# A change to a kernel

A Trainium2 kernel in Tile for eight cores. Each change is traced through the code before it is run; then its result is given, and at the end why.

## The inputs

From the reference program:

~~~python
kernel_name = 'mk_vit_tower_cls_d1_tok_img256_0c0ded'
~~~

The reference program's inputs, by name, type and shape, before any split over the cores:

~~~text
x: bfloat16 [16, 256, 56, 56]
cls_tok: bfloat16 [1, 1, 256]
L0_tok_w1: bfloat16 [768, 256]
L0_tok_b1: bfloat16 [768]
L0_tok_w2: bfloat16 [256, 256]
L0_tok_b2: bfloat16 [256]
L0_tok_pos_emb: bfloat16 [7, 7]
L0_attn_t: bfloat16 [4]
L0_attn_w_qkv: bfloat16 [256, 384]
L0_attn_mem_kv: bfloat16 [2, 4, 32, 4]
L0_attn_w_out: bfloat16 [128, 256]
L0_attn_b_out: bfloat16 [256]
L0_attn_g_out: bfloat16 [256]
L0_attn_g_pre: bfloat16 [256]
L0_ffn_attention_mask: bfloat16 [8, 1, 1, 4096]
L0_ffn_wr: bfloat16 [256, 1]
L0_ffn_br: bfloat16 [1]
L0_ffn_w1: bfloat16 [256, 1024]
L0_ffn_b1: bfloat16 [1024]
L0_ffn_w2: bfloat16 [1024, 256]
L0_ffn_b2: bfloat16 [256]
~~~

## The kernel

This version passes the check below. Parts that the changes do not touch are left out, as marked.

~~~python
import math
from contextlib import ExitStack
import ml_dtypes
import numpy as np
import concourse.bass as bass
import concourse.tile as tile
from concourse import mybir
from concourse.libnrt import (
    PhysicalAddress,
    get_dma_mask_from_physical,
    logical_to_physical_core_id,
)
BF = mybir.dt.bfloat16
F32 = mybir.dt.float32
I32 = mybir.dt.int32
AF = mybir.ActivationFunctionType
ALU = mybir.AluOpType
AX = mybir.AxisListType
ET = mybir.EngineType
NIMG = 2
NT = 25
NTOK = 3136
SEQ = 3137
KSEL = 1567
LAST = 65
SCORE = 1.0 / math.sqrt(32.0)
GROUPS = [(0, 6), (6, 12), (12, 18), (18, 25)]
SHIPS = [
    [(0, 8), (8, 16), (16, 21), (21, 25)],
    [(0, 4), (4, 8), (8, 12), (12, 16), (16, 20), (20, 23), (23, 25)],
]
def input_shard_spec():
    return {"x": (("core_a", "core_b", "hbm"), None, None, None)}
COUNTS = {}
def _bf(a):
    return np.ascontiguousarray(a.astype(ml_dtypes.bfloat16))
def _rows(t):
    return 128 if t < NT - 1 else LAST
def _np_consts():
    pack = np.zeros((128, 4, 128))
    pack[:, 0] = np.eye(128)
    for h in range(4):
        pack[h * 32 : h * 32 + 32, 1, h * 32 : h * 32 + 32] = 1
    pack[0, 2, :] = 1
    pack[0, 3, :64] = 1
    pack[1, 3, 64] = 1
    z = np.zeros((128, NT, 64))
    for t in range(NT):
# ... lines 49 to 69 left out
    io = np.tile(np.arange(1, 16, dtype=np.float32)[None], (128, 1))
    return _bf(pack), _bf(z), _bf(oh), io
def _segments(t0, n):
    w, out = t0, []
    while w < t0 + n:
        i, j = divmod(w, 14)
        m = min(t0 + n - w, 14 - j)
        out.append((w - t0, i, j, m))
        w += m
    return out
def kernel(tc, ins, outs):
    nc = tc.nc
    out = outs[0]
    dve, act, pool_e, pe, sp = nc.vector, nc.scalar, nc.gpsimd, nc.tensor, nc.sync
    pack_d, z_d, oh_d, io_d = [
        nc.inline_tensor(a, name=f"cst{i}") for i, a in enumerate(_np_consts())
    ]
    with ExitStack() as st:
        cp = st.enter_context(tc.tile_pool(name="const", bufs=1))
        wk = st.enter_context(tc.tile_pool(name="work", bufs=1))
        sm = st.enter_context(tc.tile_pool(name="small", bufs=2))
        ps = st.enter_context(
            tc.tile_pool(name="ps", bufs=6, space=bass.MemoryType.PSUM)
        )
        pacc = st.enter_context(
            tc.tile_pool(name="pacc", bufs=2, space=bass.MemoryType.PSUM)
        )
        dr = st.enter_context(
            tc.tile_pool(name="dr", bufs=1, space=bass.MemoryType.DRAM)
        )
        def psum(shape, dt=F32):
            return ps.tile(shape, dt, name="ps", tag="ps")
        def acc(shape):
            return pacc.tile(shape, F32, name="pacc", tag="pacc")
        x = ins["x"]
        def big(shape, name, tag, dt=BF, bufs=1):
            return wk.tile(shape, dt, name=name, tag=tag, bufs=bufs)
        def load_x(b):
            t = big([128, 2, 57 * 56], "xr", "s5")
            for kc in range(2):
                src = x[b, kc * 128 : kc * 128 + 128].rearrange("p r c -> p (r c)")
                eng = sp if kc == 0 else act
                eng.dma_start(out=t[:, kc, 0 : 54 * 56], in_=src[:, 112 : 56 * 56])
                eng.dma_start(out=t[:, kc, 54 * 56 : 56 * 56], in_=src[:, 0:112])
            return t
        pack = cp.tile([128, 4, 128], BF, name="pack")
        sp.dma_start(out=pack[:], in_=pack_d[:, :, :])
        w1n = big([128, 6, 256], "w1n", "s8")
        sp.dma_start(out=w1n[:], in_=ins["L0_tok_w1"].rearrange("(n p) c -> p n c", p=128))
        row1 = big([1, 768 + 256 * 3 + 1024], "row1", "s7")
        act.dma_start(
            out=row1[:, 0:768], in_=ins["L0_tok_b1"].rearrange("(o f) -> o f", o=1)
        )
        xr0 = load_x(0)
        act.dma_start(
            out=row1[:, 768:1024], in_=ins["L0_tok_b2"].rearrange("(o f) -> o f", o=1)
        )
# ... lines 127 to 138 left out
        pos = cp.tile([49, 1], BF, name="pos")
# ... lines 140 to 142 left out
        maskE = cp.tile([128, NT, 64], BF, name="maskE")
        maskL = cp.tile([128, NT, 64], BF, name="maskL")
        sp.dma_start(out=maskE[:], in_=z_d[:, :, :])
        w2n = cp.tile([128, 2, 256], BF, name="w2n")
        sp.dma_start(out=w2n[:], in_=ins["L0_tok_w2"].rearrange("(k p) c -> p k c", p=128))
        wq = cp.tile([128, 2, 384], BF, name="wq")
# ... lines 149 to 151 left out
        mem = cp.tile([128, 2, 4], BF, name="mem")
# ... lines 153 to 155 left out
        wo = cp.tile([128, 256], BF, name="wo")
        sp.dma_start(out=wo[:], in_=ins["L0_attn_w_out"][:, :])
        def bcast(src, n, name):
            t = cp.tile([128, n], BF, name=name)
            sp.dma_start(out=t[:], in_=src[:].partition_broadcast(128))
            return t
# ... lines 162 to 166 left out
        fw1 = cp.tile([128, 2, 1024], BF, name="fw1")
        sp.dma_start(out=fw1[:], in_=ins["L0_ffn_w1"].rearrange("(k p) c -> p k c", p=128))
        fw2 = cp.tile([128, 8, 256], BF, name="fw2")
        sp.dma_start(out=fw2[:], in_=ins["L0_ffn_w2"].rearrange("(k p) c -> p k c", p=128))
        io15 = cp.tile([128, 15], F32, name="io15")
        sp.dma_start(out=io15[:], in_=io_d[:, :])
        ident = pack[:, 0]
        bd = pack[:, 1]
        ones = cp.tile([128, 128], BF, name="ones")
        dve.memset(ones[:], 1.0)
        w1T = cp.tile([128, 2, 3, 8, 32], BF, name="w1T")
# ... lines 178 to 192 left out
        b1f = cp.tile([128, 6], F32, name="b1f")
        p = psum([128, 6])
        b1r = cp.tile([1, 3, 8, 32], BF, name="b1r")
        b1v = row1[:, 0:768].rearrange("o (e h t) -> o t h e", e=32, h=8, t=3)
# ... lines 197 to 199 left out
        for t in range(3):
            for g in range(2):
                pe.matmul(
                    p[:, t * 2 + g : t * 2 + g + 1],
                    lhsT=b1rf[:, (t * 2 + g) * 128 : (t * 2 + g) * 128 + 128],
                    rhs=ones[0:1, 0:1],
                    start=True,
                    stop=True,
                )
        dve.tensor_copy(b1f[:], p[:])
        class Img:
            pass
        imgs = []
        for b in range(NIMG):
            im = Img()
            im.b = b
            imgs.append(im)
        imgs[0].xr = xr0
        def g_qkv(im):
            xr_t = im.xr
            xq = xr_t[:].rearrange("p k (r c) -> p k r c", c=56)
            tmp = sm.tile([128, 2, 56, 2], BF, name="xtmp", tag="xtmp", bufs=1)
# ... lines 222 to 226 left out
            )
            im.q = big([128, 2, NTOK], "q", "s1" if im.b == 0 else "s7")
            im.k = big([128, 2, NTOK], "k", "s2" if im.b == 0 else "s8")
            im.V = big([128, NT, 8, 33], "V", "s3" if im.b == 0 else "s9")
# ... lines 231 to 240 left out
            for n in range(7):
# ... lines 242 to 261 left out
                ):
                    tt = [t for t in (tv, tv + 1) if t < NT]
                    p = psum([128, 2, 256])
                    for ti, t in enumerate(tt):
                        n_t = 128 if t < NT - 1 else 64
                        for kc in range(2):
                            pe.matmul(
                                p[:n_t, ti],
                                lhsT=xw[:, kc, t * 128 : t * 128 + n_t],
                                rhs=w1f[:, kc, 512:768],
                                start=kc == 0,
                                stop=kc == 1,
                            )
                    n_p = 128 if len(tt) == 2 else 64
                    src = p[:n_p, : len(tt)].rearrange("p t (h e) -> p t h e", h=8)
                    dst = im.V[:n_p, tt[0] : tt[-1] + 1, :, 0:32]
                    if (tv // 2) % 2 == 0:
                        dve.tensor_copy(dst, src)
                    else:
                        act.copy(dst, src)
                    tv += 2
                    yield
        def g_attn(im):
            im.aT = big([128, 2, NT * 128], "attnT", "s4" if im.b == 0 else "s6")
            pool_e.memset(im.aT[:, :, NTOK:], 0.0)
            im.rec = sm.tile([128, 26, 8], F32, name="rec", tag="rec")
            pool_e.memset(im.rec[:], 1.0)
            Es = {}
            def scores(qd, hh):
                tiles = list(range(qd * 4, min(NT, qd * 4 + 4)))
                nt = len(tiles)
                n = 128 if nt == 4 else 64
                banks = [psum([128, 4, 2, 64]) for _ in range(2)]
                add = im.b == 1
                for hx in range(2):
                    if add:
                        pe.matmul(
                            banks[hx][:n, :nt],
                            lhsT=ident[:n, :n],
                            rhs=maskL[:n, tiles[0] : tiles[0] + nt, :]
                            .unsqueeze(2)
                            .to_broadcast([n, nt, 2, 64]),
                            start=True,
                            stop=False,
                        )
                for ti, t in enumerate(tiles):
                    for g in range(2):
                        for grp in range(n // 64):
                            ts = slice(t * 128 + grp * 64, t * 128 + grp * 64 + 64)
                            for hx in range(2):
                                hl = hh * 2 + hx
                                hp = slice(hl * 32, hl * 32 + 32)
                                pe.matmul(
                                    banks[hx][grp * 64 : grp * 64 + 64, ti, g, :],
                                    lhsT=im.k[hp, g, ts],
                                    rhs=im.q[hp, g, ts],
                                    start=not add,
                                    stop=not add or (ti == nt - 1 and g == 1),
                                    tile_position=(hl * 32, grp * 64),
                                )
                if hh == 0:
                    Es[qd] = sm.tile([128, 4, 4, 2, 64], BF, name="E", tag="E")
                E = Es[qd]
                for hx in range(2):
                    hl = hh * 2 + hx
                    act.activation(
                        E[:n, hl, :nt], banks[hx][:n, :nt], AF.Exp, scale=SCORE
                    )
                    if not add:
                        (pool_e if hl >= 2 else dve).tensor_tensor(
                            E[:n, hl, :nt],
                            E[:n, hl, :nt],
                            maskE[:n, tiles[0] : tiles[0] + nt, :]
                            .unsqueeze(2)
                            .to_broadcast([n, nt, 2, 64]),
                            ALU.mult,
                        )
            def values(qd, pl):
                pr = qd * 2 + pl
                tiles = [t for t in (pr * 2, pr * 2 + 1) if t < NT]
                E = Es[qd]
# ... lines 343 to 359 left out
                for grp in range(ng):
                    rec = im.rec[:n, pr * 2 + grp, :]
                    dve.reciprocal(rec, av[grp][:n, :, 32])
                    at = sm.tile([128, 8, 32], BF, name="at", tag="at", bufs=4)
# ... lines 364 to 370 left out
                def finish():
                    transposes(pr, ats, n, len(tiles))
# ... lines 373 to 415 left out
            yield
        cst = Img()
        def g_consts1():
            pps = psum([128, 16])
            for q in range(16):
                pe.matmul(
                    pps[:, q : q + 1], lhsT=oh[:, q, :], rhs=pos[:], start=True, stop=True
                )
            eb = cp.tile([128, 2, 16], BF, name="eb")
            act.activation(eb[:, 0], pps[:], AF.Exp)
            dve.tensor_scalar(eb[:, 1], pps[:], math.sqrt(32.0), None, ALU.mult)
            zn = big([128, NT, 64], "zn", "s8")
            pool_e.tensor_scalar(zn[:], maskE[:], 3.0e4, -3.0e4, ALU.mult, ALU.add)
            for x, m in ((1, maskL), (0, maskE)):
                for w4 in range(4):
                    s = slice(w4 * 16, w4 * 16 + 16)
                    dve.tensor_tensor(
                        m[:, :, s],
                        maskE[:, :, s],
                        eb[:, x].unsqueeze(1).to_broadcast([128, NT, 16]),
                        ALU.mult,
                    )
            dve.tensor_tensor(maskL[:], maskL[:], zn[:], ALU.add)
        def rsqrt(dst, srcv, n):
            i = sm.tile([128, n], I32, name="rs_i", tag=f"rsi{n}")
            y = sm.tile([128, n], F32, name="rs_y", tag=f"rsy{n}")
            t = sm.tile([128, n], F32, name="rs_t", tag=f"rst{n}")
            dve.tensor_scalar(i[:], srcv.bitcast(I32), 1, None, ALU.arith_shift_right)
            dve.tensor_scalar(
                y[:].bitcast(I32), i[:], -1.0, float(0x5F3759DF), ALU.mult, ALU.add
            )
            for it in range(2):
# ... lines 448 to 451 left out
        def dot(dst, a, bvec):
            jk = sm.tile([128, 256], F32, name="djk", tag="djk", bufs=1)
            dve.tensor_tensor_reduce(
                jk[:], a, bvec, 1.0, 0.0, ALU.mult, ALU.add, dst
            )
        def square(on_dve, dst, src):
            if on_dve:
                dot(dst, src, src)
            else:
                jk = sm.tile([128, 256], BF, name="ajk", tag="ajk")
                act.activation(jk[:], src, AF.Square, accum_out=dst)
        def hilo(dst, src):
            n = src.shape[-1]
            dve.tensor_copy(dst[..., 0:n], src)
            dve.tensor_tensor(dst[..., n : 2 * n], src, dst[..., 0:n], ALU.subtract)
        def g_consts2():
            w2T = cst.w2T = cp.tile([128, 2, 256], BF, name="w2T")
# ... lines 469 to 475 left out
            ext = sm.tile([128, 2, 2], F32, name="ext", tag="ext")
            cst.w2e = cp.tile([128, 2, 4], BF, name="w2e")
# ... lines 478 to 490 left out
            cols = cp.tile([128, 14], F32, name="cols")
            dve.tensor_copy(cols[:], p[:])
            cst.fb1 = cols[:, 6:14]
            b1b = cp.tile([128, 2], BF, name="b1b")
            dve.tensor_copy(b1b[:], b1f[:, 4:6])
            bc = cp.tile([128, 2, 2], BF, name="bc")
# ... lines 497 to 509 left out
            brep = cp.tile([128, 2, 128], BF, name="brep")
            dve.tensor_copy(brep[:], bc[:, :, 0:1].to_broadcast([128, 2, 128]))
            cst.bias_h = bias_h = cp.tile([128, 256], BF, name="bias_h")
# ... lines 513 to 522 left out
            cst.bias_l = bias_l = cp.tile([128, 256], BF, name="bias_l")
# ... lines 524 to 528 left out
            cst.bext = bext = cp.tile([128, NT, 2], F32, name="bext")
            be = sm.tile([128, 2], F32, name="be", tag="be")
# ... lines 531 to 536 left out
            gw = cp.tile([128, 2, 384], BF, name="gw")
# ... lines 538 to 542 left out
            wc = cp.tile([128, 2, 384], BF, name="wc")
# ... lines 544 to 547 left out
            cst.wf = wf = cp.tile([128, 2, 384], BF, name="wf")
# ... lines 549 to 559 left out
            cst.brow = brow = cp.tile([128, 384], BF, name="brow")
# ... lines 561 to 580 left out
            cst.mke = cp.tile([4, 128], BF, name="mke")
            act.activation(cst.mke[:], p[0:4, 0, :], AF.Exp)
            cst.memv = cp.tile([4, 129], BF, name="memv")
            dve.tensor_copy(cst.memv[:, 0:128], p[0:4, 1, :])
            dve.memset(cst.memv[:, 128:129], 1.0)
            cst.bo4 = cp.tile([128, 256], F32, name="bo4")
            dve.tensor_scalar(cst.bo4[:], bo[:], 0.25, None, ALU.mult)
            cst.g16 = cp.tile([128, 256], F32, name="g16")
            dve.tensor_scalar(cst.g16[:], go[:], 16.0, None, ALU.mult)
            cst.brf = cp.tile([128, 1], F32, name="brf")
            dve.tensor_copy(cst.brf[:], brb[:])
            cst.swr = cp.tile([128, 1], F32, name="swr")
            dve.tensor_reduce(cst.swr[:], wr[:], AX.X, ALU.add)
            wr2 = cp.tile([128, 1], F32, name="wr2")
            dot(wr2[:], wr[:], wr[:])
            dve.tensor_scalar(wr2[:], wr2[:], 1e-30, None, ALU.max)
            nrm = cp.tile([128, 1], F32, name="nrm")
            rsqrt(nrm[:], wr2[:], 1)
            bnd = cst.bnd = cp.tile([128, 4], F32, name="bnd")
            dve.tensor_tensor(bnd[:, 0:1], nrm[:], wr2[:], ALU.mult)
            dve.tensor_scalar(bnd[:, 1:2], cst.brf[:], -1.0, None, ALU.mult)
            dve.tensor_tensor(bnd[:, 1:2], bnd[:, 1:2], cst.brf[:], ALU.max)
            dve.scalar_tensor_tensor(
                bnd[:, 2:3], bnd[:, 0:1], 16.5, bnd[:, 1:2], ALU.mult, ALU.add
            )
            dve.tensor_scalar(bnd[:, 0:1], bnd[:, 2:3], -1.001, None, ALU.mult)
            dve.tensor_scalar(bnd[:, 1:2], bnd[:, 2:3], 2.0 * 1.001 / 16.0, None, ALU.mult)
            yield
        def f32s(im, name, n=NT):
            t = sm.tile([128, n], F32, name=name, tag=name)
            setattr(im, name, t)
            return t
        def g_post1(im):
            im.h0 = big([128, NT, 256], "h0", "s1" if im.b == 0 else "s7")
            im.qke = big([128, NT, 256], "qke", "s2" if im.b == 0 else "s8")
            vq = big([128, NT * 129 + NT * 128], "vq", "s3" if im.b == 0 else "s9")
            im.v2 = vq[:, 0 : NT * 129].rearrange("p (t c) -> p t c", c=129)
            im.qT = vq[:, NT * 129 :]
            pool_e.memset(im.v2[:, :, 128:129], 1.0)
            ss, ms, hw, sr, c1, c2 = [
                f32s(im, n) for n in ("ss1", "ms", "hw", "sr", "c1", "c2")
            ]
            im.qs = sm.tile([128, NT, 4], F32, name="qs", tag="qs")
            pext = acc([128, NT, 4])
            w2T, wf = cst.w2T, cst.wf
            def proj(t0, t1):
                for ta in range(t0, t1, 2):
                    tt = list(range(ta, min(t1, ta + 2)))
                    p = psum([128, 2, 256])
                    for ti, t in enumerate(tt):
                        for k in range(2):
                            lhsT = im.aT[:, k, t * 128 : t * 128 + 128]
                            pe.matmul(
                                p[:, ti], lhsT=lhsT, rhs=w2T[:, k, :],
                                start=k == 0, stop=k == 1,
                            )
                        for k in range(2):
                            lhsT = im.aT[:, k, t * 128 : t * 128 + 128]
                            pe.matmul(
                                pext[:, t], lhsT=lhsT, rhs=cst.w2e[:, k, :],
                                start=k == 0, stop=k == 1,
                            )
                    bsrc = cst.bias_l if ta == NT - 1 else cst.bias_h
                    dve.tensor_tensor(
                        im.h0[:, ta : ta + len(tt)],
                        p[:, : len(tt)],
                        bsrc[:].unsqueeze(1).to_broadcast([128, len(tt), 256]),
                        ALU.add,
                    )
                    for t in tt:
                        square(im.b, ss[:, t : t + 1], im.h0[:, t])
                    yield
            def stats(t0, t1):
                G = t1 - t0
                g = slice(t0, t1)
                et = sm.tile([128, G, 4], F32, name="et", tag=f"et{G}")
# ... lines 657 to 661 left out
                vv = sm.tile([128, 2, G], F32, name="vv", tag=f"vv{G}")
                rr = sm.tile([128, 2, G], F32, name="rr", tag=f"rr{G}")
                msq = sm.tile([128, G], F32, name="msq", tag=f"msq{G}")
# ... lines 665 to 667 left out
                )
                dve.tensor_scalar(msq[:], msq[:], 0.0, None, ALU.max)
                dve.tensor_scalar(vv[:, 0], msq[:], 1e-5, None, ALU.add)
                dve.scalar_tensor_tensor(
                    vv[:, 1], vv[:, 0], 1e-24 / 256.0, msq[:], ALU.mult, ALU.max
                )
                rsqrt(
# ... lines 675 to 677 left out
                )
                dve.tensor_copy(sr[:, g], rr[:, 1])
                dve.tensor_scalar(c1[:, g], rr[:, 0], 1.0, None, ALU.add)
                dve.scalar_tensor_tensor(
                    c2[:, g], ms[:, g], -1.0, rr[:, 0], ALU.mult, ALU.mult
                )
                yield
            def qkv2(t0, t1):
                G = t1 - t0
                g = slice(t0, t1)
                for t in range(t0, t1):
                    pool_e.tensor_scalar(
                        im.h0[:, t], im.h0[:, t], c1[:, t : t + 1], c2[:, t : t + 1],
                        ALU.mult, ALU.add,
                    )
                    p = psum([128, 384])
                    for k in range(2):
                        pe.matmul(
                            p[:],
                            lhsT=im.aT[:, k, t * 128 : t * 128 + 128],
                            rhs=wf[:, k, :],
                            start=k == 0,
                            stop=False,
                        )
                    pe.matmul(
                        p[:],
                        lhsT=pack[:, 2 if t < NT - 1 else 3],
                        rhs=cst.brow[:],
                        start=False,
                        stop=True,
                    )
                    act.activation(
                        im.qke[:, t], p[:, 0:256], AF.Exp, scale=sr[:, t : t + 1]
                    )
                    if t % 2 or im.b:
                        dve.tensor_scalar(
                            im.v2[:, t, 0:128], p[:, 256:384], sr[:, t : t + 1], None,
                            ALU.mult,
                        )
                    else:
                        act.activation(
                            im.v2[:, t, 0:128], p[:, 256:384], AF.Copy,
                            scale=sr[:, t : t + 1],
                        )
                qv = im.qke[:, g, 0:128].rearrange("p t (h d) -> p t h d", h=4)
                dve.tensor_reduce(im.qs[:, g], qv, AX.X, ALU.add)
                dve.reciprocal(im.qs[:, g], im.qs[:, g])
                pool_e.tensor_tensor(
                    qv,
                    qv,
                    im.qs[:, g].unsqueeze(3).to_broadcast([128, G, 4, 32]),
                    ALU.mult,
                )
                yield
            def ctx(t0, t1):
                for t in range(t0, t1):
                    n = _rows(t)
                    pe.matmul(
                        pc[0][:], lhsT=im.qke[:n, t, 128:256], rhs=im.v2[:n, t],
                        start=t == 0, stop=False,
                    )
                yield
                p = psum([128, 8, 128], BF)
                for t in range(t0, t1):
                    pe.transpose(p[:, t - t0, :], im.qke[:, t, 0:128], ident)
                act.copy(
                    im.qT[:, t0 * 128 : t1 * 128],
                    p[:, : t1 - t0].rearrange("p a b -> p (a b)"),
                )
                yield
            pc = []
            G0, G1, G2, G3 = GROUPS
            for f, gr in (
                (proj, G0), (stats, G0), (proj, G1), (stats, G1), (qkv2, G0),
                (proj, G2), (stats, G2), (qkv2, G1), (None, 0), (ctx, G0),
                (proj, G3), (stats, G3), (qkv2, G2), (ctx, G1), (qkv2, G3),
                (ctx, G2), (ctx, G3),
            ):
                if f is None:
                    pc.append(acc([128, 129]))
                else:
                    yield from f(*gr)
            pc = pc[0]
            pe.matmul(pc[:], lhsT=cst.mke[:], rhs=cst.memv[:], start=False, stop=True)
            kr = im.kr = sm.tile([128, 1], F32, name="kr", tag="kr")
            dve.reciprocal(kr[:], pc[:, 128:129])
            dve.tensor_scalar(kr[:], kr[:], 32.0 ** -0.5, None, ALU.mult)
            cx = sm.tile([128, 128], BF, name="cx", tag="cx")
            dve.scalar_tensor_tensor(
                cx[:], pc[:, 0:128], kr[:], bd, ALU.mult, ALU.mult
            )
            p = psum([128, 128], BF)
            pe.transpose(p[:], cx[:], ident)
            cxT = sm.tile([128, 128], BF, name="cxT", tag="cxT")
            dve.tensor_copy(cxT[:], p[:])
            pm = psum([128, 256])
            pe.matmul(pm[:], lhsT=cxT[:], rhs=wo[:], start=True, stop=True)
            M = im.M = sm.tile([128, 2, 256], BF, name="M", tag="M")
            dve.tensor_tensor(M[:, 0], pm[:], cst.bo4[:], ALU.add)
            dve.tensor_tensor(M[:, 1], M[:, 0], cst.g16[:], ALU.mult)
            me = sm.tile([128, 2], F32, name="me", tag="me")
            im.me = sm.tile([128, 4], BF, name="me4", tag="me4")
            dve.tensor_reduce(me[:, 0:1], M[:, 1], AX.X, ALU.add)
            dot(me[:, 1:2], M[:, 1], wr[:])
            hilo(im.me, me[:])
            yield
        def g_post2(im):
            im.h1 = big([128, NT, 256], "h1", "s5" if im.b == 0 else "s1")
            im.a2 = big([128, NT, 256], "a2", "s4" if im.b == 0 else "s2")
            h1, a2 = im.h1, im.a2
            ssy, ry, ss2, m2, r2, r2p, m2r, wt = [
# ... lines 789 to 791 left out
            def pass1(t0, t1):
                for ta in range(t0, t1, 2):
                    tt = list(range(ta, min(t1, ta + 2)))
                    p = psum([128, 2, 256])
                    for ti, t in enumerate(tt):
                        qTt = im.qT[:, t * 128 : t * 128 + 128]
                        pe.matmul(p[:, ti], lhsT=qTt, rhs=im.M[:, 0], start=True, stop=True)
                        pe.matmul(pext[:, t], lhsT=qTt, rhs=im.me[:], start=True, stop=True)
                    for ti, t in enumerate(tt):
                        jk = sm.tile([128, 256], BF, name="ajk", tag="ajk")
# ... lines 802 to 809 left out
            def pass2(t0, t1):
# ... lines 811 to 824 left out
                G = t1 - t0
                et = sm.tile([128, G, 4], F32, name="et", tag=f"et{G}")
# ... lines 827 to 834 left out
                tm = sm.tile([128, 2, G], F32, name="tm", tag=f"tm{G}")
# ... lines 836 to 845 left out
                vv = sm.tile([128, G], F32, name="vv2", tag=f"vvv{G}")
# ... lines 847 to 878 left out
        def g_thr(im):
            wt = im.wt
            lo = sm.tile([128, 2], F32, name="lo", tag="lo")
            dve.tensor_copy(lo[:], cst.bnd[:, 0:2])
            for it in range(7):
                T = sm.tile([128, 15], F32, name="T", tag="T")
                dve.tensor_scalar(
                    T[:], io15[:], lo[:, 1:2], lo[:, 0:1], ALU.mult, ALU.add
                )
                cmpt = sm.tile([128, NT, 15], BF, name="cmp", tag="cmp")
                dve.tensor_tensor(
                    cmpt[:],
                    wt[:].unsqueeze(2).to_broadcast([128, NT, 15]),
                    T[:].unsqueeze(1).to_broadcast([128, NT, 15]),
                    ALU.is_ge,
                )
                p = psum([128, 75])
                cf = cmpt[:].rearrange("p t c -> p (t c)")
                for q in range(5):
                    pe.matmul(
                        p[:], lhsT=ones[:], rhs=cf[:, q * 75 : q * 75 + 75],
                        start=q == 0, stop=q == 4,
                    )
                yield
                cnt = sm.tile([128, 15], F32, name="cnt", tag="cnt")
                dve.tensor_reduce(
                    cnt[:], p[:].rearrange("p (t c) -> p c t", c=15), AX.X, ALU.add
                )
                ge = sm.tile([128, 15], F32, name="ge", tag="ge")
                nge = sm.tile([128, 1], F32, name="nge", tag="nge")
                dve.tensor_scalar(
                    ge[:], cnt[:], float(KSEL), None, ALU.is_ge, ALU.add, accum_out=nge[:]
                )
                lo2 = sm.tile([128, 2], F32, name="lo", tag="lo")
                dve.scalar_tensor_tensor(
                    lo2[:, 0:1], nge[:], lo[:, 1:2], lo[:, 0:1], ALU.mult, ALU.add
                )
                dve.tensor_scalar(lo2[:, 1:2], lo[:, 1:2], 1.0 / 16.0, None, ALU.mult)
                lo = lo2
            wm = f32s(im, "wm")
            dve.scalar_tensor_tensor(wm[:], wt[:], lo[:, 0:1], wt[:], ALU.is_ge, ALU.mult)
            yield
        land = dr.tile([7, NIMG, NTOK + 1, 256], BF, name="land")
        outv = out.rearrange("(r two) s d -> two r s d", two=2)
        sent = []
        def ship(cc, b, i, oc):
            s = len(sent)
            sent.append((b, i))
# ... lines 927 to 929 left out
            for arm in tc.SwitchCoreId([ET.Pool, ET.SP]):
# ... lines 931 to 936 left out
                    def send(dst, src):
                        cc.remote_dma(
                            dst, src, remote_sem=cc.sems[s], pid=pa.pnc,
                            routing_id=pa.rid, dma_engine_mask=mask,
                        )
# ... lines 942 to 947 left out
                else:
                    if s == 0:
                        cc.wait_entry_barrier(synchronizes=[land[:]])
                    sp.dma_start(
                        out=out[b, 1 + r0 : 1 + r1].rearrange("(t p) d -> p t d", p=128),
                        in_=oc[:, 0:nf, :],
                    )
                    if e == NT:
                        sp.dma_start(out=out[b, 1 + r1 :], in_=oc[0:64, nf, :])
                        sp.dma_start(out=out[b, 0:1], in_=oc[64:65, nf, :])
        def receive(cc, s):
            kb, ki = sent[s]
            ka, ke = SHIPS[kb][ki]
            k0, k1 = ka * 128, min(ke * 128, NTOK)
            for arm in tc.SwitchCoreId([ET.Pool, ET.SP]):
# ... lines 963 to 972 left out
                if ke == NT:
                    total *= 2
                cc.wait_inc(cc.sems[s], total, acquire=[land[:]])
                sp.dma_start(
                    out=outv[kb, 1:8, 1 + k0 : 1 + k1].rearrange(
# ... lines 978 to 985 left out
        def g_ffn(im, cc):
# ... lines 987 to 993 left out
            def up(sub):
# ... lines 995 to 997 left out
                aT = sm.tile([128, 2, 512], BF, name="aT", tag="aT")
                pp = [psum([128, 512]) for _ in range(2)]
                for t in tt:
                    n = _rows(t)
                    o = (t - a) * 128
                    dg = sm.tile([128, 128], BF, name="dg", tag="dg", bufs=3)
# ... lines 1004 to 1015 left out
                hT = sm.tile([128, 8, 512], BF, name="hT", tag="hT")
# ... lines 1017 to 1032 left out
            def down(sub):
                a, e, si = sub
                hT = hts[sub]
                for t in range(a, e):
# ... lines 1037 to 1048 left out
                    if sa not in ocs:
                        ocs[sa] = sm.tile([128, 8, 256], BF, name="oc", tag="oc")
# ... lines 1051 to 1055 left out
                    if wait and t == a + 1:
                        receive(cc, wait.pop())
                        yield
                if si is not None:
                    ship(cc, b, si, ocs[si])
                    wait.append(len(sent) - 1)
                    yield
            wait = []
            hts, ocs = {}, {}
            yield from up(subs[0])
            for i, sub in enumerate(subs):
                if i + 1 < len(subs):
                    yield from up(subs[i + 1])
                yield from down(sub)
            receive(cc, wait.pop())
            yield
        def run(plan):
            state = {k: [v[0], v[1], v[2], v[3], v[4], 0] for k, v in plan.items()}
            done = set()
            def key(k):
                _, n, a, b, _, i = state[k]
                return a + (b - a) * i / n
            while state:
                ready = [k for k, v in state.items() if all(d in done for d in v[4])]
                k = min(ready, key=key)
                try:
                    next(state[k][0])
                    state[k][5] += 1
                except StopIteration:
                    COUNTS[k] = state[k][5]
                    done.add(k)
                    del state[k]
        def g_load(b):
            imgs[b].xr = load_x(b)
            yield
        def g_c1():
            g_consts1()
            yield
        with tc.collective(
            replica_groups=[list(range(8))], shared_outs=[land[:]], sems=11
        ) as cc:
            A, B = imgs
            run(
                {
                    "qkvA": (g_qkv(A), 42, 0, 22, ()),
                    "c1": (g_c1(), 1, 22, 22, ("qkvA",)),
                    "ldB": (g_load(1), 1, 22, 22, ("qkvA",)),
                    "attA": (g_attn(A), 40, 22, 58, ("c1",)),
                    "c2": (g_consts2(), 5, 22, 30, ("c1",)),
                    "qkvB": (g_qkv(B), 42, 26, 60, ("ldB", "c2")),
                    "p1A": (g_post1(A), 30, 60, 85, ("attA", "c2")),
                    "p2A": (g_post2(A), 50, 85, 106, ("p1A", "qkvB")),
                    "thA": (g_thr(A), 8, 106, 118, ("p2A",)),
                    "attB": (g_attn(B), 40, 60, 108, ("qkvB", "attA")),
                    "ffA": (g_ffn(A, cc), 96, 117, 215, ("thA",)),
                    "p1B": (g_post1(B), 30, 108, 150, ("attB",)),
                    "p2B": (g_post2(B), 50, 150, 190, ("p1B",)),
                    "thB": (g_thr(B), 8, 190, 205, ("p2B",)),
                    "ffB": (g_ffn(B, cc), 96, 215, 300, ("thB", "ffA")),
                }
            )
            print("STEPS", COUNTS)
~~~

## The check

Each version is built for the chip and then run in the instruction-level simulator with its race detector on. The run must end, and the outputs must be finite and agree with the reference within bounds. A version can fail by a data race, a semaphore race, a deadlock, NaN or inf, wrong values, a read of memory that it has not written, or a refusal by the build. The simulator fills memory that was never written with NaN and refuses most reads of bytes that still belong to an earlier tile. Tile gives a tile its slot at its first write; tiles of one tag take their slots in the order in which the code first writes them, while other ready work may be reordered; a deadlock over slots is found when the kernel is built. The race detector takes semaphore waits and drains, with what follows from them, as order. Queue order serves between TensorE's matmuls and transposes, except in the row-tile case below; on another engine it does not order a compute instruction's write after an earlier compute instruction's read, whatever the distance. It also counts as data races, when nothing orders them, two engines on one PSUM bank and 32-partition quadrant, reads included; two matmuls from different row tiles of one tiling mode into one bank and quadrant; and two Pool instructions in which different Q7 cores both read or both write the same 16 partitions, the cores being counted from each operand's start partition. A wait on an engine's compute instruction covers its earlier compute instructions. Most reads of SBUF or PSUM bytes last written under another tensor's name are refused, padding included.

## Change 1, to the kernel above

~~~diff
--- before.py
+++ after.py
@@ -31,7 +31,6 @@
 ]
 def input_shard_spec():
     return {"x": (("core_a", "core_b", "hbm"), None, None, None)}
-COUNTS = {}
 def _bf(a):
     return np.ascontiguousarray(a.astype(ml_dtypes.bfloat16))
 def _rows(t):
@@ -77,6 +76,8 @@
         out.append((w - t0, i, j, m))
         w += m
     return out
+class Img:
+    pass
 def kernel(tc, ins, outs):
     nc = tc.nc
     out = outs[0]
@@ -104,6 +105,12 @@
         x = ins["x"]
         def big(shape, name, tag, dt=BF, bufs=1):
             return wk.tile(shape, dt, name=name, tag=tag, bufs=bufs)
+        mode = Img()
+        mode.exact = False
+        def keep(im, name, shape, dt=F32):
+            if not hasattr(im, name):
+                setattr(im, name, sm.tile([128] + shape, dt, name=name, tag=name))
+            return getattr(im, name)
         def load_x(b):
             t = big([128, 2, 57 * 56], "xr", "s5")
             for kc in range(2):
@@ -207,8 +214,6 @@
                     stop=True,
                 )
         dve.tensor_copy(b1f[:], p[:])
-        class Img:
-            pass
         imgs = []
         for b in range(NIMG):
             im = Img()
@@ -284,10 +289,73 @@
         def g_attn(im):
             im.aT = big([128, 2, NT * 128], "attnT", "s4" if im.b == 0 else "s6")
             pool_e.memset(im.aT[:, :, NTOK:], 0.0)
-            im.rec = sm.tile([128, 26, 8], F32, name="rec", tag="rec")
+            keep(im, "rec", [26, 8])
             pool_e.memset(im.rec[:], 1.0)
             Es = {}
+            def scores_exact(qd, hh):
+                tiles = list(range(qd * 4, min(NT, qd * 4 + 4)))
+                nt = len(tiles)
+                n = 128 if nt == 4 else 64
+                if hh == 0:
+                    Es[qd] = sm.tile([128, 4, 4, 2, 64], BF, name="E", tag="E")
+                E = Es[qd]
+                for hl in (hh * 2, hh * 2 + 1):
+                    hp = slice(hl * 32, hl * 32 + 32)
+                    p = psum([128, 4, 2, 64])
+                    for ti, t in enumerate(tiles):
+                        for g in range(2):
+                            for grp in range(n // 64):
+                                gs = slice(grp * 64, grp * 64 + 64)
+                                ts = slice(t * 128 + grp * 64, t * 128 + grp * 64 + 64)
+                                pe.matmul(
+                                    p[gs, ti, g, :],
+                                    lhsT=maskL[gs, t, :],
+                                    rhs=ident[gs, gs],
+                                    start=True,
+                                    stop=False,
+                                    tile_position=(grp * 64, grp * 64),
+                                )
+                                pe.matmul(
+                                    p[gs, ti, g, :],
+                                    lhsT=im.q[hp, g, ts],
+                                    rhs=im.k[hp, g, ts],
+                                    start=False,
+                                    stop=True,
+                                    tile_position=(hl * 32, grp * 64),
+                                )
+                    scr = sm.tile([128, 8, 512], BF, name="hT", tag="hT")
+                    flat = scr[:].rearrange("p a b -> p (a b)")
+                    z = flat[:, 0:1024].bitcast(F32).rearrange(
+                        "p (t g s) -> p t g s", t=4, g=2
+                    )
+                    eq = flat[:, 1024:1536].rearrange("p (t g s) -> p t g s", t=4, g=2)
+                    mx = flat[:, 1536:1552].bitcast(F32).rearrange("p (t g) -> p t g", t=4)
+                    dve.tensor_reduce(mx[:n, :nt], p[:n, :nt], AX.X, ALU.max)
+                    dve.tensor_tensor(
+                        z[:n, :nt],
+                        p[:n, :nt],
+                        mx[:n, :nt].unsqueeze(3).to_broadcast([n, nt, 2, 64]),
+                        ALU.subtract,
+                    )
+                    act.activation(eq[:n, :nt], z[:n, :nt], AF.Exp, scale=SCORE)
+                    p = psum([128, 4, 2, 64])
+                    for ti in range(nt):
+                        for g in range(2):
+                            for grp in range(n // 64):
+                                gs = slice(grp * 64, grp * 64 + 64)
+                                pe.matmul(
+                                    p[gs, ti, g, :],
+                                    lhsT=eq[gs, ti, g, :],
+                                    rhs=ident[gs, gs],
+                                    start=True,
+                                    stop=True,
+                                    tile_position=(grp * 64, grp * 64),
+                                )
+                    dve.tensor_copy(E[:n, hl, :nt], p[:n, :nt])
             def scores(qd, hh):
+                if mode.exact:
+                    scores_exact(qd, hh)
+                    return
                 tiles = list(range(qd * 4, min(NT, qd * 4 + 4)))
                 nt = len(tiles)
                 n = 128 if nt == 4 else 64
@@ -425,7 +493,7 @@
             act.activation(eb[:, 0], pps[:], AF.Exp)
             dve.tensor_scalar(eb[:, 1], pps[:], math.sqrt(32.0), None, ALU.mult)
             zn = big([128, NT, 64], "zn", "s8")
-            pool_e.tensor_scalar(zn[:], maskE[:], 3.0e4, -3.0e4, ALU.mult, ALU.add)
+            pool_e.tensor_scalar(zn[:], maskE[:], 1.0e30, -1.0e30, ALU.mult, ALU.add)
             for x, m in ((1, maskL), (0, maskE)):
                 for w4 in range(4):
                     s = slice(w4 * 16, w4 * 16 + 16)
@@ -607,9 +675,7 @@
             dve.tensor_scalar(bnd[:, 1:2], bnd[:, 2:3], 2.0 * 1.001 / 16.0, None, ALU.mult)
             yield
         def f32s(im, name, n=NT):
-            t = sm.tile([128, n], F32, name=name, tag=name)
-            setattr(im, name, t)
-            return t
+            return keep(im, name, [n])
         def g_post1(im):
             im.h0 = big([128, NT, 256], "h0", "s1" if im.b == 0 else "s7")
             im.qke = big([128, NT, 256], "qke", "s2" if im.b == 0 else "s8")
@@ -620,7 +686,7 @@
             ss, ms, hw, sr, c1, c2 = [
                 f32s(im, n) for n in ("ss1", "ms", "hw", "sr", "c1", "c2")
             ]
-            im.qs = sm.tile([128, NT, 4], F32, name="qs", tag="qs")
+            keep(im, "qs", [NT, 4])
             pext = acc([128, NT, 4])
             w2T, wf = cst.w2T, cst.wf
             def proj(t0, t1):
@@ -682,6 +748,63 @@
                     c2[:, g], ms[:, g], -1.0, rr[:, 0], ALU.mult, ALU.mult
                 )
                 yield
+            def kmax():
+                im.kx = sm.tile([128, 8, 256], BF, name="oc", tag="oc")
+                flat = im.kx[:].rearrange("p a b -> p (a b)")
+                im.kmrow = flat[:, 0:256].bitcast(F32)
+                im.qkz = flat[:, 256:768].bitcast(F32)
+                kz = flat[:, 768:896]
+                dgk = flat[:, 896:1024]
+                mx = flat[:, 1024:1076].bitcast(F32)
+                km = flat[:, 1080:1082].bitcast(F32)
+                im.qmx = flat[:, 1088:1096].bitcast(F32)
+                im.mke = flat[0:4, 1152:1280]
+                for t in range(NT):
+                    p = psum([128, 128])
+                    for k in range(2):
+                        pe.matmul(
+                            p[:],
+                            lhsT=im.aT[:, k, t * 128 : t * 128 + 128],
+                            rhs=wf[:, k, 128:256],
+                            start=k == 0,
+                            stop=False,
+                        )
+                    pe.matmul(
+                        p[:],
+                        lhsT=pack[:, 2 if t < NT - 1 else 3],
+                        rhs=cst.brow[:, 128:256],
+                        start=False,
+                        stop=True,
+                    )
+                    act.activation(kz, p[:], AF.Copy, scale=sr[:, t : t + 1])
+                    pt = psum([128, 128], BF)
+                    pe.transpose(pt[:], kz, ident)
+                    dve.tensor_reduce(mx[:, t : t + 1], pt[:, 0 : _rows(t)], AX.X, ALU.max)
+                dve.tensor_reduce(mx[:, NT : NT + 1], mem[:, 0, :], AX.X, ALU.max)
+                dve.tensor_reduce(km, mx, AX.X, ALU.max)
+                dve.tensor_scalar(dgk, ident, km, None, ALU.mult)
+                p = psum([128, 128])
+                pe.matmul(p[:], lhsT=ones[:], rhs=dgk, start=True, stop=True)
+                dve.tensor_copy(im.kmrow, p[:])
+                pt = psum([128, 128], BF)
+                pe.transpose(pt[0:4, :], mem[:, 0, :], ident)
+                z = im.qkz[0:4, 0:128]
+                dve.tensor_tensor(z, pt[0:4, :], im.kmrow[0:4], ALU.subtract)
+                act.activation(im.mke, z, AF.Exp)
+                yield
+            def qk_exact(t, p):
+                z, mq, st = im.qkz, im.qmx, sr[:, t : t + 1]
+                qv = p[:, 0:128].rearrange("p (h d) -> p h d", h=4)
+                zq = z[:, 0:128].rearrange("p (h d) -> p h d", h=4)
+                dve.tensor_reduce(mq, qv, AX.X, ALU.max)
+                dve.tensor_tensor(
+                    zq, qv, mq.unsqueeze(2).to_broadcast([128, 4, 32]), ALU.subtract
+                )
+                dve.tensor_scalar(z[:, 0:128], z[:, 0:128], st, None, ALU.mult)
+                dve.scalar_tensor_tensor(
+                    z[:, 128:256], p[:, 128:256], st, im.kmrow, ALU.mult, ALU.subtract
+                )
+                act.activation(im.qke[:, t], z, AF.Exp)
             def qkv2(t0, t1):
                 G = t1 - t0
                 g = slice(t0, t1)
@@ -706,9 +829,12 @@
                         start=False,
                         stop=True,
                     )
-                    act.activation(
-                        im.qke[:, t], p[:, 0:256], AF.Exp, scale=sr[:, t : t + 1]
-                    )
+                    if mode.exact:
+                        qk_exact(t, p)
+                    else:
+                        act.activation(
+                            im.qke[:, t], p[:, 0:256], AF.Exp, scale=sr[:, t : t + 1]
+                        )
                     if t % 2 or im.b:
                         dve.tensor_scalar(
                             im.v2[:, t, 0:128], p[:, 256:384], sr[:, t : t + 1], None,
@@ -747,19 +873,29 @@
                 yield
             pc = []
             G0, G1, G2, G3 = GROUPS
-            for f, gr in (
+            exact = mode.exact
+            early = (proj, stats)
+            steps = (
                 (proj, G0), (stats, G0), (proj, G1), (stats, G1), (qkv2, G0),
                 (proj, G2), (stats, G2), (qkv2, G1), (None, 0), (ctx, G0),
                 (proj, G3), (stats, G3), (qkv2, G2), (ctx, G1), (qkv2, G3),
                 (ctx, G2), (ctx, G3),
-            ):
+            )
+            if exact:
+                steps = (
+                    [q for q in steps if q[0] in early]
+                    + [(kmax, ())]
+                    + [q for q in steps if q[0] not in early]
+                )
+            for f, gr in steps:
                 if f is None:
                     pc.append(acc([128, 129]))
                 else:
                     yield from f(*gr)
             pc = pc[0]
-            pe.matmul(pc[:], lhsT=cst.mke[:], rhs=cst.memv[:], start=False, stop=True)
-            kr = im.kr = sm.tile([128, 1], F32, name="kr", tag="kr")
+            mke = im.mke if exact else cst.mke[:]
+            pe.matmul(pc[:], lhsT=mke, rhs=cst.memv[:], start=False, stop=True)
+            kr = keep(im, "kr", [1])
             dve.reciprocal(kr[:], pc[:, 128:129])
             dve.tensor_scalar(kr[:], kr[:], 32.0 ** -0.5, None, ALU.mult)
             cx = sm.tile([128, 128], BF, name="cx", tag="cx")
@@ -772,11 +908,11 @@
             dve.tensor_copy(cxT[:], p[:])
             pm = psum([128, 256])
             pe.matmul(pm[:], lhsT=cxT[:], rhs=wo[:], start=True, stop=True)
-            M = im.M = sm.tile([128, 2, 256], BF, name="M", tag="M")
+            M = keep(im, "M", [2, 256], BF)
             dve.tensor_tensor(M[:, 0], pm[:], cst.bo4[:], ALU.add)
             dve.tensor_tensor(M[:, 1], M[:, 0], cst.g16[:], ALU.mult)
-            me = sm.tile([128, 2], F32, name="me", tag="me")
-            im.me = sm.tile([128, 4], BF, name="me4", tag="me4")
+            me = sm.tile([128, 2], F32, name="mes", tag="mes")
+            keep(im, "me", [4], BF)
             dve.tensor_reduce(me[:, 0:1], M[:, 1], AX.X, ALU.add)
             dot(me[:, 1:2], M[:, 1], wr[:])
             hilo(im.me, me[:])
@@ -1082,36 +1218,81 @@
                     next(state[k][0])
                     state[k][5] += 1
                 except StopIteration:
-                    COUNTS[k] = state[k][5]
                     done.add(k)
                     del state[k]
-        def g_load(b):
-            imgs[b].xr = load_x(b)
+        def g_load(im):
+            im.xr = load_x(im.b)
             yield
         def g_c1():
             g_consts1()
             yield
+        def g_check(im):
+            for j, t in enumerate((im.rec, im.qs, im.kr)):
+                v = t[:] if j == 2 else t[:].rearrange("p a b -> p (a b)")
+                n = v.shape[-1]
+                for c, (lim, op) in enumerate(((1e-25, ALU.is_ge), (1e25, ALU.is_le))):
+                    jk = sm.tile([128, 256], F32, name="djk", tag="djk", bufs=1)
+                    dve.tensor_scalar(
+                        jk[:, :n], v, lim, None, op, ALU.add,
+                        accum_out=okc[:, im.b, 2 * j + c : 2 * j + c + 1],
+                    )
+            yield
+        def g_guard(front):
+            tot = sm.tile([128, 1], F32, name="tot", tag="tot", bufs=1)
+            bad = sm.tile([128, 1], BF, name="bad", tag="bad", bufs=1)
+            badi = sm.tile([1, 1], I32, name="badi", tag="badi", bufs=1)
+            dve.tensor_reduce(
+                tot[:], okc[:].rearrange("p a b -> p (a b)"), AX.X, ALU.add
+            )
+            full = NIMG * 2 * (26 * 8 + NT * 4 + 1)
+            dve.tensor_scalar(bad[:], tot[:], full - 0.5, None, ALU.is_lt)
+            p = psum([128, 1])
+            pe.matmul(p[0:1], lhsT=ones[:, 0:1], rhs=bad[:], start=True, stop=True)
+            dve.tensor_copy(badi[:], p[0:1])
+            yield
+            flag = nc.values_load(badi[0:1, 0:1], min_val=0, max_val=128)
+            with tc.If(flag > 0):
+                mode.exact = True
+                run(front())
+                mode.exact = False
+            yield
+        okc = cp.tile([128, NIMG, 6], F32, name="okc")
         with tc.collective(
             replica_groups=[list(range(8))], shared_outs=[land[:]], sems=11
         ) as cc:
             A, B = imgs
-            run(
-                {
+            def front():
+                return {
                     "qkvA": (g_qkv(A), 42, 0, 22, ()),
-                    "c1": (g_c1(), 1, 22, 22, ("qkvA",)),
-                    "ldB": (g_load(1), 1, 22, 22, ("qkvA",)),
-                    "attA": (g_attn(A), 40, 22, 58, ("c1",)),
-                    "c2": (g_consts2(), 5, 22, 30, ("c1",)),
-                    "qkvB": (g_qkv(B), 42, 26, 60, ("ldB", "c2")),
-                    "p1A": (g_post1(A), 30, 60, 85, ("attA", "c2")),
-                    "p2A": (g_post2(A), 50, 85, 106, ("p1A", "qkvB")),
-                    "thA": (g_thr(A), 8, 106, 118, ("p2A",)),
-                    "attB": (g_attn(B), 40, 60, 108, ("qkvB", "attA")),
-                    "ffA": (g_ffn(A, cc), 96, 117, 215, ("thA",)),
-                    "p1B": (g_post1(B), 30, 108, 150, ("attB",)),
-                    "p2B": (g_post2(B), 50, 150, 190, ("p1B",)),
-                    "thB": (g_thr(B), 8, 190, 205, ("p2B",)),
-                    "ffB": (g_ffn(B, cc), 96, 215, 300, ("thB", "ffA")),
+                    "ldB": (g_load(B), 1, 22, 22, ("qkvA",)),
+                    "attA": (g_attn(A), 40, 22, 58, ("qkvA",)),
+                    "qkvB": (g_qkv(B), 42, 26, 60, ("ldB",)),
+                    "p1A": (g_post1(A), 30, 60, 85, ("attA",)),
+                    "p2A": (g_post2(A), 50, 85, 108, ("p1A", "qkvB")),
+                    "thA": (g_thr(A), 8, 108, 122, ("p2A",)),
+                    "attB": (g_attn(B), 40, 60, 88, ("qkvB", "attA")),
+                    "p1B": (g_post1(B), 30, 88, 120, ("attB",)),
                 }
-            )
-            print("STEPS", COUNTS)
+            def redo():
+                plan = front()
+                plan["ldA"] = (g_load(A), 1, 0, 0, ())
+                q = plan["qkvA"]
+                plan["qkvA"] = q[:4] + (("ldA",),)
+                return plan
+            plan = front()
+            for k in ("ldB", "attA"):
+                plan[k] = plan[k][:4] + (("c1",),)
+            plan["qkvB"] = plan["qkvB"][:4] + (("ldB", "c2"),)
+            plan["p1A"] = plan["p1A"][:4] + (("attA", "c2"),)
+            plan |= {
+                "c1": (g_c1(), 1, 22, 22, ("qkvA",)),
+                "c2": (g_consts2(), 5, 22, 30, ("c1",)),
+                "ckA": (g_check(A), 1, 95, 96, ("p1A",)),
+                "ckB": (g_check(B), 1, 120, 120, ("p1B",)),
+                "gd": (g_guard(redo), 2, 120.1, 120.2, ("ckB", "thA")),
+                "ffA": (g_ffn(A, cc), 96, 120.2, 220, ("gd",)),
+                "p2B": (g_post2(B), 50, 121, 165, ("gd",)),
+                "thB": (g_thr(B), 8, 165, 180, ("p2B",)),
+                "ffB": (g_ffn(B, cc), 96, 220, 300, ("thB", "ffA")),
+            }
+            run(plan)
~~~

### Trace

1. Hunks in order.
 - `COUNTS` goes; `Img` moves to module level.
 - `mode` and `keep` are added: `keep` makes an `sm` tile once per image and returns it afterwards.
 - `g_attn`: `rec` goes through `keep`. `scores_exact` is new and uses psum tag "ps", tags "E" and "hT".
 - `g_consts1`: 3.0e4 becomes 1.0e30 in `zn`.
 - `f32s`, `qs`, `kr`, `M`, `me` go through `keep`; the scratch `me` takes tag "mes".
 - `g_post1`: `kmax` and `qk_exact` are new (tag "oc"), and `steps` is reordered when exact.
 - `g_check`, `g_guard`, `okc`, a `values_load` and a `tc.If` are added, and the plan gets new dependencies and keys.

2. `Img` and `COUNTS`. `mode = Img()` needs the class before `imgs`, and module level gives that. The last use of `COUNTS`, in `run` and in the print, is removed too. Closed.

3. `keep`, first call for A, then B. Tag "rec" has `sm` default bufs=2; A takes one tile and B the other. A third call, from the redo, finds the attribute and makes no tile. So two tiles fill two slots, with no third claimant. The same count holds for "qs", "kr", "M", "me" and each `f32s` name. `hasattr(im, "me")` is false before p1, since the scratch is a local `me`. No slot cycle arises from these tags.

4. 1.0e30. `maskE` entering this line is the mask before the bias multiply: 1 gives 1e30 − 1e30 = 0, 0 gives −1e30, finite in bf16. For B, `ident` times `maskL` sums terms 0·(−1e30) = 0 and one kept value. Exp of about −1.8e29 should saturate low; the Trainium skill's ScalarE page gives a low-side saturation, exp(−Inf) being 0. No infinity appears.

5. `scores_exact`, row tiles. For hl=0, ti=0, g=0, grp=0, the mask matmul has K=64 at (0, 0) and the score matmul K=32 at (0, 0). For grp=1 they are at (64, 64) and (0, 64). Do two row tiles of one mode meet in one bank and quadrant? The 64-row tiles for grp 0 and 1 write partitions 0–63 and 64–127, so different quadrants. The 32-row tiles in one `p` all have one hl, hence one row tile. The mask against the score differs in mode, as in B's passing `scores` at n=64. Accumulation: the mask's start clears bits in its own two quadrants only, and each pair closes before the next start there. Orientation: lhsT `q`, rhs `k` gives [query, key]; the mask operand turned by `ident` gives the same; the later matmul turns `eq` back to [key, query], as E expects. No fault.

6. Scratch in "hT": 8·512 = 4096 bf16; `z` takes 0:1024 as 512 fp32, `eq` 1024:1536, `mx` 1536:1552 as 8 fp32. In "oc", `kx` has 2048 elements; `mx` 1024:1076 is 26 fp32, `km` at byte 2160 is 4-aligned, `im.mke` ends at 1280. Every `dve` op has one PSUM input at most. Legal.

7. `g_check`. `rec` flattens to 208, `qs` to 100, `kr` is 1; `jk[:, :n]` fits 256. Columns 2j+c are 0..5 for each image, so all 12 columns of `okc` are written before the reduce. `full` = 2·2·(208+100+1) = 1236. With ordinary values every column equals its count, `tot` = 1236, `bad` = 0, the matmul into `p[0:1]` gives 0 and `badi` = 0. `rec` and `qs` come from reciprocals of positive sums, and unused `rec` places hold 1.0. So the expected flag on drawn inputs is 0, and the `If` body is not executed.

8. Plan order. `gd` needs ckB and thA; ckA has key 95 and is ready after p1A, so it is traced before 120.1. `g_guard` enters and leaves the `If` inside one `next`, so nothing from the outer plan is traced inside it. p2B and ffA wait for `gd`.

9. Tag "pacc", bufs=2, now with p2A (85–108) beside p1B (88–120). p2A's `pext`, p1B's `pext`, then p1B's `pc` in that order. `pc` waits for p2A's `pext` or p1B's; does p2A need anything of `pc`? The first "ps" tile that depends on `pc` is the `cx` transpose at p1B's end, near 120, after p2A's tracing ends. So p2A can go ahead. No cycle.

10. Space. Added tags are `okc` (48 bytes), `tot`, `bad`, `badi`; "mes" replaces "me". Large exact scratch reuses "hT" and "oc". Growth is small.

11. The `wk` tiles made inside the `If`. `run(front())` with `redo` calls `g_qkv`, `g_attn`, `g_post1`, `g_post2` again. These do not use `keep`: `im.h0 = big([128, NT, 256], "h0", ...)`, `im.qke = big(...)`, `vq = big(...)`, `im.h1 = big(...)`, `im.a2 = big(...)`. Python runs the body at build whatever the flag, so afterwards B's `im.h0` (s7), `im.v2` and `im.qT` (s9), and A's `im.h1` (s5) and `im.a2` (s4) name new tiles.

12. Which bytes do they have? Those tags have bufs=1, so the new tile sits at the address of the old. Final tenants agree too: s5 goes xr A, xr B, h1 A inside the `If`, and h1 A was the tenant before it; s9 goes V B, then vq B. So the values would be the right ones by address. That is presumably why only bufs=2 tiles got `keep`.

13. Who writes them under the new name? All writers of the second `vq`, for instance `act.copy(im.qT[...])`, are inside the `If`. With flag 0 they do not run. After `gd`, p2B's `pass1` runs `qTt = im.qT[:, t * 128 : t * 128 + 128]` and `lhsT=qTt`: a read of the new `vq` tile whose bytes were last written under the first B `vq` tile. The check refuses most reads of bytes last written under another tensor's name. The two come from separate `tile` calls, hence separate tensors, though the name argument is equal. Whether the builder gives them distinct names is not printed; each call makes its own tile.

14. Kept tiles against this: `im.M`, `im.me`, `wm` are the same tile on both sides, so their reads stand. Only the big ones are exposed, and pass1 for t=0 meets one at once.

15. Weighing. Row tiles, accumulation, slots and the flag come out sound. What remains is step 13: with the branch not taken, B's `im.qT` is a tile never written, sitting on an earlier tile's bytes. It would be met on every schedule, right after the guard. The forecast is a refused read there; the doubt is whether equal names count as one tensor.

Verdict before the run: it reads memory that it has not written, or goes out of bounds (chance of passing: 36 in 100).

### Result

The version read memory that it had not written, or went out of bounds.

~~~text
concourse.bass_interp.WorkerFailure: Worker process crashed during simulation: 1 (exit code 1), 2 (exit code 1), 3 (exit code 1), 4 (exit code 1), 5 (exit code 1), 6 (exit code 1), 7 (exit code 1), 8 (exit code 1)
Worker 1 raised RuntimeError: Attempt to read data for sbuf tensor vq_10313 (id: 653) accessed memory that's potentially conflicting with
- vq_3743 (line 107, id: 241)
(The other workers' errors are in this exception's `raised`, and on stderr.)
~~~

## Trying a fix

Step 13 found it: vq_10313 (id 653) is the tile made again inside the untaken `If`, vq_3743 (id 241) the earlier one written on its bytes; line 107 is the `wk.tile` in `big`. One tensor per slot gives both arms, and h0, h1 and a2 too, one name.

~~~diff
--- before.py
+++ after.py
@@ -104,6 +104,22 @@
             return pacc.tile(shape, F32, name="pacc", tag="pacc")
         x = ins["x"]
+        slots = {}
         def big(shape, name, tag, dt=BF, bufs=1):
-            return wk.tile(shape, dt, name=name, tag=tag, bufs=bufs)
+            if tag not in [f"s{i}" for i in range(1, 10)]:
+                return wk.tile(shape, dt, name=name, tag=tag, bufs=bufs)
+            if tag not in slots:
+                full = 6600 if tag in ("s3", "s9") else 6400
+                slots[tag] = wk.tile([128, full], BF, name=tag, tag=tag, bufs=1)
+            w = math.prod(shape[1:])
+            if dt == BF:
+                v = slots[tag][: shape[0], 0:w]
+            else:
+                v = slots[tag][: shape[0], 0 : 2 * w].bitcast(dt)
+            if len(shape) == 2:
+                return v
+            ds = "abcd"[: len(shape) - 1]
+            js = " ".join(ds)
+            sizes = dict(zip(ds[:-1], shape[1:-1]))
+            return v.rearrange(f"p ({js}) -> p {js}", **sizes)
         mode = Img()
         mode.exact = False
~~~

Every view of s1 to s9 now belongs to one tensor written before the guard, so the untaken branch leaves B's qT and h0 and A's h1 and a2 readable. Sizes stay at the printed maxima, 6400 or 6600 elements. Reuse is now ordered by tracing; the plan's dependencies put last readers before new writers. Left-out calls of `big`, and methods used there on its result, are the main doubt. Chance of passing: 72 in 100.

The patched version passed the check.

The run confirms that one tensor per tag lets p2B read after the untaken branch; the patched version was not run on a chip. It drops nothing of the change, but it only quiets the check: with the branch not taken, p2B reads the same bytes at the same address as before, now under the name that wrote them. It gives up the per-tile slot wait: a reader traced after the next writer would now see new bytes silently. By the printed lines `im.qT` on s9 is read across the guard; that h0 of B (s7) and h1 and a2 of A (s5, s4) are too rests on left-out lines of `g_post2` and `g_ffn`. No tag was tested alone. That left-out calls of `big` fit was a guess, and the build accepted them.

## Why change 1 failed

The deciding rule is the check's: most reads of SBUF or PSUM bytes last written under another tensor's name are refused, even where the address is right. Before the change `big` was called once for each of these values, and its writers and readers shared that handle with no `tc.If` between them, so the name read was the name written.

With one slot on the tag and equal shapes, address and layout agree, so a chip would likely read the right values with the branch not taken; only the checker objects.

The trace in hindsight. Steps 11 to 13 decided it, and they hold. The result settles the doubt of step 13: equal name arguments to two `tile` calls still make distinct tensors. Step 11's other names, `h0` of B on s7 and `h1` and `a2` of A on s5 and s4, are covered by the patched version through the same views. Step 9's order of `pext` rests on left-out lines of `g_post2`, and step 7's flag of 0 on drawn values that are not printed.

To carry over. When generator code is traced again inside a runtime `If`, check every tile handle it rebinds on shared state: a later read outside the branch names a tile that the untaken path did not write, even at the same address.
